# A change to a kernel

A Trainium2 kernel in raw Bass. Each change is traced through the code before it is run; then its result is given, and at the end why.

## The inputs

From the reference program:

~~~python
kernel_name = 'mk_metaformer_d1_conv_nhwc128_321da1'
~~~

The reference program's inputs, by name, type and shape:

~~~text
x: float32 [16, 128, 128, 128]
L0_conv_wq: float32 [128, 128]
L0_conv_bq: float32 [128]
L0_conv_wk: float32 [128, 128]
L0_conv_bk: float32 [128]
L0_conv_wv: float32 [128, 128]
L0_conv_bv: float32 [128]
L0_conv_wo: float32 [128, 128]
L0_conv_bo: float32 [128]
L0_conv_gamma: float32 [128]
L0_conv_beta: float32 [128]
L0_ffn_gate_w: float32 [64, 128]
L0_ffn_gate_b: float32 [64]
L0_ffn_weight1: float32 [64, 129, 512]
L0_ffn_weight2: float32 [64, 513, 128]
~~~

## The kernel

This version passes the check below. Parts that the changes do not touch are left out, as marked.

~~~python
from contextlib import ExitStack
import concourse.bass as bass
from concourse import mybir
F32 = mybir.dt.float32
U32 = mybir.dt.uint32
ALU = mybir.AluOpType
ACT = mybir.ActivationFunctionType
AX = mybir.AxisListType.X
P = 128
W = 128
TI = 4
NI = P // TI
IC = 4
NK = NI // IC
TC = TI * IC
CW = TC * W
IW = TI * W
XR = 4
NO = 3
HEADS = 8
E = 64
K = 8
EPS_C, EPS_O, EPS_T = 1e-6, 1e-5, 1e-5
SI = 8
NS = NI // SI
SW = SI * TI // 2 * P
HID = 512
HC = HID // P
L_LOAD, L_BNA, L_STA, L_U, L_TRU, L_UT, L_GRAM = 0, 6, 10, 11, 17, 18, 19
S_MUT, S_G, S_A1, S_ATT, S_WP, S_MT = 49, 51, 52, 53, 55, 56
L_MY, L_BNO, L_N, L_GB = 57, 58, 59, 60
L_BNZ, L_STZ, L_STORE = 67, 71, 66
# ... lines 33 to 44 stand in the diff
    with ExitStack() as ctx:
        def sb(name, shape, dt=F32):
            return ctx.enter_context(nc.sbuf_tensor(name, shape, dt))
        def bank(name):
            return ctx.enter_context(nc.psum_tensor(name, [P, 512], F32))
        def sem(name):
            return ctx.enter_context(nc.semaphore(name))
        U = sb("U", [P, 2, NK, CW])
        xa = sb("xa", [P, XR, CW])
        UT = sb("UT", [P, 2, IW])
        zT = sb("zT", [P, 2, IW])
        Ls = sb("Ls", [P, 2, TI * E])
        LTS = sb("LTS", [P, 2, SW])
        ident = sb("ident", [P, P])
# ... lines 59 to 78 left out
        stO = sb("stO", [P, 2, TI, 3])
# ... lines 80 to 82 left out
        CD = sb("CD", [P, 2, 2 * NS * K + NS])
        CI = sb("CI", [P, 2, NS * K], U32)
        NM = sb("NM", [P, 2, NS])
        ci = sb("ci", [P, 2, NS * K], U32)
        soff = sb("soff", [P, NS * K])
        XV = sb("XV", [P, 2, NS * K]); XT = sb("XT", [P, 2, NS * K]); XS = sb("XS", [P, 2, NS])
        tv = sb("tv", [P, K]); tp = sb("tp", [P, K], U32); tpf = sb("tpf", [P, K]); ng = sb("ng", [P, 1])
        pos = sb("pos", [P, 2 * NS * K])
        hot = sb("hot", [P, K, 2 * NS * K])
        tok8 = sb("tok8", [P, K]); e8 = sb("e8", [P, K]); eL = sb("eL", [P, 2, NS])
        sm = sb("sm", [P, 2 + 2 * NS])
# ... lines 94 to 108 stand in the diff
                return v.rearrange("p (a b) -> p a b", a=dims[0])
# ... lines 110 to 138 stand in the diff
        O = [bank(f"O{i}") for i in range(NO)]
        L, MB = LM[:, 0:TI * E], LM[:, TI * E:512]
        s_const = sem("s_const"); s_iota = sem("s_iota"); s_setup = sem("s_setup"); s_wtp = sem("s_wtp"); s_wtc = sem("s_wtc")
        s_x = [sem(f"s_x{i}") for i in range(XR)]
        s_acc = [sem(f"s_acc{i}") for i in range(2 * NK)]
        s_store = [sem(f"s_store{i}") for i in range(2 * NK)]
        s_setup_dve = sem("s_setup_dve")
        names = ("a_bn a_var a_ln a_rstd a_mu u_ready tru ut_ready gram mut muts g g_copied a1 a1s att att_s "
                 "nmx pexp prs p_ready wp wps mt mt_ready my o_bn o_var o_ln o_r o_rs n_done pool_g gb "
# ... lines 148 to 158 stand in the diff
            return c if it is None else it * 2 + c
        def cnt(b, per, extra):
            c, it = b
            base = c * per + extra
            return base if it is None else it * (2 * per) + base
        def item(b, t, lag, per=1):
            c, it = b
            off, i = divmod(t - lag, NI)
# ... lines 167 to 172 stand in the diff
        def dma_uses(b, extra=0):
            c, it = b
            base = 16 * (c // 2 + 1 + extra)
            return base if it is None else it * 16 + base
        def bodies(eng, body):
            for c in range(LOOP0):
                body((c, None))
            with eng.Fori(0, LOOPS) as it:
                body((LOOP0, it))
                body((LOOP0 + 1, it))
            for c in range(NB, LAST):
# ... lines 184 to 186 left out
        def utile(b, i, j):
            o = (i % IC) * IW + j * W
            return U[:, b[0] % 2, i // IC, o:o + W]
# ... lines 190 to 194 left out
        def _(sp):
# ... lines 196 to 204 left out
            def body(b):
                for t in range(NI):
                    if r := item(b, t, L_LOAD, IC):
                        a, k = r
                        wait(sp, S["u_ready"], cnt(a, NK, k - XR + 1))
                        bv = val(a)
                        sp.dma_start(xa[:, k % XR:k % XR + 1, :],
                                     x_v[:, bass.ds(bv, 1), k * CW:(k + 1) * CW]).then_inc(s_x[k % XR], 16)
                    if r := item(b, t, L_STORE, IC):
                        a, k = r
                        n = a[0] % 2 * NK + k
                        wait(sp, s_acc[n], dma_uses(a))
                        bv = val(a)
# ... lines 218 to 223 stand in the diff
            sp.dma_start(b1s, w1[:, W, :]).then_inc(s_bias, 16)
            sp.dma_start(b2s, w2[:, HID, :]).then_inc(s_bias, 16)
            def weights(e, n, s, first):
                if not first:
                    sp.wait_ge(R_["o"], n - WR + 1)
                sp.dma_start(wring[:, s:s + 1, 0:HID], w1v[0:W, bass.ds(e, 1), :]).then_inc(s_w[s], 16)
                sp.dma_start(wring[:, s, HID:2 * HID].rearrange("p (a c o) -> p a c o", a=1, c=HC),
                             w2v[:, bass.ds(e, 1), :, :]).then_inc(s_w[s], 16)
            for s in range(WR):
                weights(s, s, s, True)
# ... lines 234 to 241 stand in the diff
            gp.memset(ident[:, :], 0.0).then_inc(s_iota, 1)
            gp.memset(mask[:, :], 0.0).then_inc(s_iota, 1)
            gp.memset(pick[:, :, :], 0.0).then_inc(s_iota, 1)
            pool.wait_ge(s_iota, 3)
            gp.affine_select(out=ident[:, :], in_=ident[:, :], compare_op=ALU.not_equal, fill=1.0, base=0,
                             pattern=[[-1, P]], channel_multiplier=1).then_inc(s_iota, 1)
            hd = P // HEADS
            mv = mask[:, :].rearrange("p (h d) -> p h d", d=hd)
            gp.affine_select(out=mv, in_=mv, compare_op=ALU.is_ge, fill=-1e30, base=0,
                             pattern=[[-hd, HEADS], [0, hd]], channel_multiplier=1).then_inc(s_iota, 1)
            for g in range(2):
                pv = pick[:, g, :].rearrange("p (r e) -> p r e", r=2)
                gp.affine_select(out=pv, in_=pv, compare_op=ALU.not_equal, fill=1.0, base=-g * E,
                                 pattern=[[0, 2], [-1, E]], channel_multiplier=1).then_inc(s_iota, 1)
            pool.wait_ge(s_iota, 7)
            gp.affine_select(out=mv, in_=mv, compare_op=ALU.is_ge, fill=-1e30, base=hd - 1,
                             pattern=[[hd, HEADS], [0, hd]], channel_multiplier=-1).then_inc(s_iota, 1)
            for g in range(2):
                pool.wait_ge(s_iota, 8 + g)
                gp.iota(soff[g * E:(g + 1) * E, :].rearrange("p (s k) -> p s k", k=K),
                        pattern=[[2 * SI * TI // 2, NS], [0, K]], base=g, channel_multiplier=0,
                        allow_small_or_imprecise_dtypes=True).then_inc(s_iota, 1)
            pool.wait_ge(s_iota, 10)
            gp.iota(pos[:, :], pattern=[[1, 2 * NS * K]], base=0, channel_multiplier=0,
                    allow_small_or_imprecise_dtypes=True).then_inc(s_iota, 1)
# ... lines 267 to 272 stand in the diff
                        a, k = r
                        pool.wait_ge(S["a_rstd"], cnt(a, NK, k + 1))
                        wait(pool, S["trz"], cnt(a, NI, IC * k + IC - 2 * NI))
                        wait(pool, s_store[a[0] % 2 * NK + k], dma_uses(a, -1))
                        gp.tensor_tensor(chunk(a, k).rearrange("p (h w) -> p h w", w=W),
                                         xa[:, k % XR, :].rearrange("p (h w) -> p h w", w=W),
                                         rA[:, k % 2, :].unsqueeze(2).to_broadcast([P, TC, W]),
                                         ALU.mult).then_inc(S["u_ready"], 1)
                    if r := item(b, t, L_GB):
                        a, i = r
                        if i % 2 == 1:
                            p = i // 2
                            pool.wait_ge(S["n_done"], cnt(a, NI, i + 1))
                            o = p % 2 * 2 * IW
                            v = chunk(a, i // IC)[:, o:o + 2 * IW].rearrange("p (h w) -> p h w", w=W)
                            gp.tensor_tensor(v, v, gam_b, ALU.mult).then_inc(S["pool_g"], 1)
                            pool.wait_ge(S["pool_g"], cnt(a, NI // 2, p + 1))
                            gp.tensor_tensor(v, v, bet_b, ALU.add).then_inc(S["gb"], 1)
                            if p % 2 == 1:
                                k = i // IC
                                pool.wait_ge(S["gb"], cnt(a, NI // 2, p + 1))
                                bv = val(a)
# ... lines 295 to 331 stand in the diff
        def _(act):
            sc = nc.scalar
            sc.preload_act_table_set("natural_log_exp_and_others")
            def body(b):
                for t in range(NI):
                    if r := item(b, t, L_UT):
                        a, i = r
                        act.wait_ge(S["tru"], cnt(a, NI, i + 1))
                        wait(act, S["gram"], cnt(a, NI, i - 1))
                        sc.activation(UT[:, i % 2, :], T0[:, :], ACT.Copy).then_inc(S["ut_ready"], 1)
                    if r := item(b, t, L_ZT):
                        a, i = r
# ... lines 344 to 356 stand in the diff
                        sc.activation(sO[:, i % 2, :], vO[:, i % 2, :], ACT.Ln).then_inc(S["o_ln"], 1)
                        act.wait_ge(S["o_ln"], cnt(a, NI, i + 1))
                        sc.activation(rO[:, i % 2, :], sO[:, i % 2, :], ACT.Exp, scale=-0.5).then_inc(S["o_r"], 1)
                    if r := item(b, t, L_LTE):
                        a, i = r
                        act.wait_ge(S["tr2"], cnt(a, NI, i + 1))
                        s = i // SI
                        if i % SI == 0:
                            wait(act, S["seg_exp"], cnt(a, NS, s - 1))
# ... lines 366 to 371 stand in the diff
                        sc.activation(sA[:, :], vA[:, :], ACT.Ln).then_inc(S["a_ln"], 1)
                        act.wait_ge(S["a_ln"], cnt(a, NK, k + 1))
                        sc.activation(rA[:, k % 2, :], sA[:, :], ACT.Exp, scale=-0.5).then_inc(S["a_rstd"], 1)
                    if r := item(b, t, L_STZ, IC):
                        a, k = r
                        act.wait_ge(S["z_var"], cnt(a, NK, k + 1))
                        sc.activation(sZ[:, :], vZ[:, :], ACT.Ln).then_inc(S["z_ln"], 1)
                        act.wait_ge(S["z_ln"], cnt(a, NK, k + 1))
                        sc.activation(rZ[:, k % 2, :], sZ[:, :], ACT.Exp, scale=-0.5).then_inc(S["z_r"], 1)
                    if r := item(b, t, L_EXP, SI):
                        a, s = r
                        act.wait_ge(S["seg_nm"], cnt(a, NS, s + 1))
                        sc.activation(LTS[:, s % 2, :], LTS[:, s % 2, :], ACT.Exp, bias=NM[:, a[0] % 2, s:s + 1],
                                      accum_out=CD[:, a[0] % 2, 2 * NS * K + s:2 * NS * K + s + 1]).then_inc(S["seg_exp"], 1)
                    if (r := item(b, t, S_ATT, NI)):
                        a, _ = r
                        act.wait_ge(S["nmx"], cnt(a, 1, 1))
                        sc.activation(At[:, :], At[:, :], ACT.Exp, bias=mx[:, 0:1],
                                      accum_out=mx[:, 1:2]).then_inc(S["pexp"], 1)
                    if (r := item(b, t, S_TEXP, NI)):
                        a, _ = r
# ... lines 393 to 421 stand in the diff
            pe.wait_ge(s_iota, 7)
            pe.wait_ge(s_const, NCONST)
            for n, i in enumerate((0, 1, 3)):
                last = te.transpose(T0[:, n * P:(n + 1) * P], nat[:, i, :], ident[:, :])
            last.then_inc(s_wtp, 1)
            pe.wait_ge(s_setup, 1)
            te.transpose(L[:, 0:E], gwn[:, 1, :], ident[0:E, 0:E]).then_inc(s_wtp, 1)
            pe.wait_ge(s_wtc, 2)
            def product(a, i):
                if i == 0:
                    pe.wait_ge(S["mt_ready"], cnt(a, 1, 1))
                wait(pe, S["n_done"], cnt(a, NI, i - NO + 1 if i >= NO else i - 1))
# ... lines 434 to 436 left out
            def body(b):
                for t in range(NI):
                    if (r := item(b, t, L_MY)) and r[1] >= 2:
                        product(*r)
                    if r := item(b, t, L_GRAM):
# ... lines 442 to 445 left out
                        for j in range(TI):
                            v = UT[:, i % 2, j * W:(j + 1) * W]
                            last = te.matmul(G[:, 0:P], v, v, start=(i == 0 and j == 0), stop=False)
# ... lines 449 to 496 left out
                    if r := item(b, t, L_TR2):
# ... lines 498 to 500 left out
                        for j in range(TI // 2):
                            last = te.transpose(LT[:, j * P:(j + 1) * P], Ls[:, i % 2, j * P:(j + 1) * P], ident[:, :])
                        last.then_inc(S["tr2"], 1)
                    if r := item(b, t, L_LOG):
# ... lines 505 to 511 left out
                        for j in range(TI):
                            last = te.matmul(L[:, j * E:(j + 1) * E], zT[:, i % 2, j * W:(j + 1) * W], gwT[:, :],
                                             start=True, stop=True)
                        last.then_inc(S["lg"], 1)
                    if r := item(b, t, L_TRZ):
                        a, i = r
                        if i % IC == 0:
                            pe.wait_ge(s_acc[a[0] % 2 * NK + i // IC], dma_uses(a))
                        wait(pe, S["zt_ready"], cnt(a, NI, i))
                        for j in range(TI):
                            last = te.transpose(T1[:, j * W:(j + 1) * W], utile(a, i, j), ident[:, :])
# ... lines 523 to 575 stand in the diff
            dve.wait_ge(s_const, NCONST)
            chain = [0]
            def link(ins):
# ... lines 579 to 581 left out
            link(ve.tensor_scalar(hbk[:, :], bqk[:, 1, :], float(HW), None, ALU.mult))
            link(ve.tensor_reduce(gws[:, 0:1], gwn[:, 0, :], AX, ALU.add))
            link(ve.tensor_scalar(gws[:, 1:2], gws[:, 0:1], 1.0 / W, None, ALU.mult))
            ve.tensor_scalar(gwn[:, 1, :], gwn[:, 0, :], gws[:, 1:2], None, ALU.subtract).then_inc(s_setup, 1)
            dve.wait_ge(s_wtp, 1)
            ve.tensor_copy(wT[:, :, :], T0[:, 0:3 * P].rearrange("p (n f) -> p n f", n=3)).then_inc(s_wtc, 1)
# ... lines 588 to 590 left out
            def body(b):
                for t in range(NI):
# ... lines 593 to 596 left out
                    if r := item(b, t, L_BNO):
                        a, i = r
                        dve.wait_ge(S["my"], cnt(a, NI, i + 1))
                        for n in range(TI // 2):
                            last = ve.bn_stats(stO[:, i % 2, 2 * n:2 * n + 2, :].rearrange("p n s -> p (n s)"), pair(O[i % NO], n))
# ... lines 602 to 612 left out
                    if (r := item(b, t, S_TOP, NI)):
# ... lines 614 to 631 left out
                        M = 2 * NS * K
# ... lines 633 to 670 left out
                    if r := item(b, t, L_BNA):
                        a, i = r
                        k = i // IC
                        if i % IC == 0:
                            c, it = a
                            base = 16 * (2 * c + k // XR + 1)
                            dve.wait_ge(s_x[k % XR], base if it is None else it * 64 + base)
                            wait(dve, S["a_mu"], cnt(a, NK, k - 1))
                        for n in range(TI // 2):
                            j = i % IC * TI + 2 * n
                            last = ve.bn_stats(stA[:, k % 2, j:j + 2, :].rearrange("p n s -> p (n s)"), pair(xa[:, k % XR, :], j // 2))
                        last.then_inc(S["a_bn"], 1)
                    if r := item(b, t, L_STA, IC):
                        a, k = r
# ... lines 685 to 690 stand in the diff
                        if i % IC == 0:
                            dve.wait_ge(s_acc[a[0] % 2 * NK + k], dma_uses(a))
                        for n in range(TI // 2):
                            j = i % IC * TI + 2 * n
                            last = ve.bn_stats(stZ[:, k % 2, j:j + 2, :].rearrange("p n s -> p (n s)"), pair(chunk(a, k), j // 2))
                        last.then_inc(S["z_bn"], 1)
                    if r := item(b, t, L_STZ, IC):
# ... lines 698 to 707 stand in the diff
                        dve.wait_ge(S["lt_done"], cnt(a, NI, SI * s + SI))
                        if s == 0:
                            wait(dve, S["cross"], cnt(a, 1, -1))
                        dve.sem_inc(S["tick"], 1)
                        ve.max(CD[:, q, s * K:(s + 1) * K], LTS[:, s % 2, :]).then_inc(S["seg_v"], 1)
                    if (r := item(b, t, L_MAXI, SI)):
# ... lines 714 to 716 left out
                        dve.sem_inc(S["tick"], 1)
                        ve.max_index(CI[:, q, s * K:(s + 1) * K], CD[:, q, s * K:(s + 1) * K], LTS[:, s % 2, :]).then_inc(S["seg_i"], 1)
                        ve.tensor_scalar(NM[:, q, s:s + 1], CD[:, q, s * K:s * K + 1], -1.0, None, ALU.mult).then_inc(S["seg_nm"], 1)
# ... lines 720 to 730 left out
                    if (r := item(b, t, S_TOP + 1, NI)):
                        a, _ = r
                        M = 2 * NS * K
                        dve.wait_ge(S["t1"], cnt(a, 4, 4))
                        xt = XT[:, :, :].rearrange("p g n -> p (g n)").unsqueeze(1).to_broadcast([P, K, M])
# ... lines 736 to 738 left out
                    if (r := item(b, t, S_FIN, NI)):
                        a, _ = r
                        dve.wait_ge(S["texp"], cnt(a, 1, 1))
                        ve.tensor_tensor(sm[:, 2:2 + 2 * NS], eL[:, :, :].rearrange("p g n -> p (g n)"),
                                         XS[:, :, :].rearrange("p g n -> p (g n)"), ALU.mult).then_inc(S["t2"], 1)
                        dve.wait_ge(S["t2"], cnt(a, 5, 3))
                        ve.tensor_reduce(sm[:, 0:1], sm[:, 2:2 + 2 * NS], AX, ALU.add).then_inc(S["t2"], 1)
# ... lines 746 to 748 left out
                        bv = val(a)
                        for g in range(2):
                            h = slice(g * E, (g + 1) * E)
# ... lines 752 to 824 stand in the diff
    import numpy as np
    import concourse.bacc as bacc
    from concourse.bass_utils import run_bass_kernel_spmd as run
# ... lines 828 to 838 left out
~~~

## The check

Each version is built for the chip and then run in the instruction-level simulator with its race detector on. The run must end, and the outputs must be finite and agree with the reference within bounds. A version can fail by a data race, a semaphore race, a deadlock, NaN or inf, wrong values, a read of memory that it has not written, or a refusal by the build. The simulator fills memory that was never written with NaN and refuses most reads of bytes that still belong to an earlier tile. The race detector takes semaphore waits and drains, with what follows from them, as order. Queue order serves between TensorE's matmuls and transposes, except in the row-tile case below; on another engine it does not order a compute instruction's write after an earlier compute instruction's read, whatever the distance. It also counts as data races, when nothing orders them, two engines on one PSUM bank and 32-partition quadrant, reads included; two matmuls from different row tiles of one tiling mode into one bank and quadrant; and two Pool instructions in which different Q7 cores both read or both write the same 16 partitions, the cores being counted from each operand's start partition. A wait on an engine's compute instruction covers its earlier compute instructions. Most reads of SBUF or PSUM bytes last written under another tensor's name are refused, padding included.

## Change 1, to the kernel above

~~~diff
--- before.py
+++ after.py
@@ -33,12 +33,14 @@
 L_TRZ, L_ZT, L_LOG, L_SC, L_TR2, L_LTE = 70, 71, 72, 73, 73, 74
 L_MAX, L_MAXI, L_EXP = 82, 86, 87
 S_CAND, S_CROSS, S_TOP, S_TEXP, S_FIN = 111, 112, 112, 114, 115
+S_GATH, S_POOL, STEP = 70, 72, 1
 def program(nc, x, wq, bq, wk, bk, wv, wo, gamma, beta, gate_w, gate_b, w1, w2, out):
     NB = x.shape[0]
     HW = x.shape[2] * x.shape[3]
     SCALE = float(HW) ** -0.5
     LOOP0, LOOPS = 4, (NB - 4) // 2
-    LAST = NB + (S_FIN + NI - 1) // NI
+    LAST = NB + 3
+    assert LAST * NI > S_FIN + (NB - 1) * NI and LAST * NI > NB * NI + S_POOL + STEP * (NB - 1)
     x_v = x.rearrange("b c h w -> c b (h w)")
     out_v = out.rearrange("b c h w -> c b (h w)")
     rows_v = out.rearrange("b c h w -> (b c h) w")
@@ -94,15 +96,15 @@
         top8 = sb("top8", [P, K])
         TV = sb("TV", [P, NB * 4])
         TK = sb("TK", [P, NB * 4])
-        TKG = sb("TKG", [P, NB * 4], U32)
-        room = U[:, :, :, :].rearrange("p a k n -> p (a k n)")
-        used = [0]
-        def place(*dims, dt=F32, parts=P):
+        halves = [U[:, h, :, :].rearrange("p k n -> p (k n)") for h in range(2)]
+        used = [0, 0]
+        def place(h, *dims, dt=F32, parts=P):
             n = 1
             for d in dims:
                 n *= d
-            v = room[0:parts, used[0]:used[0] + n]
-            used[0] += n
+            assert used[h] + n <= NK * CW, (h, used)
+            v = halves[h][0:parts, used[h]:used[h] + n]
+            used[h] += n
             if dt is not F32:
                 v = v.bitcast(dt)
             if len(dims) == 2:
@@ -110,29 +112,29 @@
             if len(dims) == 3:
                 return v.rearrange("p (a b c) -> p a b c", a=dims[0], b=dims[1])
             return v
-        Q = place(NB, 4 * P, parts=E)
-        before = place(4, 4 * P)
-        EQ = place(2, 4, 4 * P)
-        D = place(2, 4 * P)
-        R = place(2, 4, W)
-        RC = place(2, 4, W)
-        fold = place(E)
-        FV = place(2, 4, E)
-        FW = place(2, 4, E)
-        allone = place(P)
-        tvb = place(2, 4); tkb = place(2, 4); wvb = place(2, 4); nfirst = place(2, 4)
-        idx = place(2, 4, dt=U32); idxs = place(NB * 4, dt=U32); idxq = place(2, 4, dt=U32)
-        boff = place(NB, 4); tkg_f = place(NB * 4)
-        stR = place(2, 4, 3); vR = place(2, 4); sR = place(2, 4); rR = place(2, 4)
-        junk = place(4 * P)
-        sel = place(E, NB, parts=E)
-        b1s = place(HID, parts=E); b2s = place(W, parts=E)
-        PT = place(E, NB)
-        HT = place(2, HC * NB)
-        OT = place(NB, E)
-        OB = place(2, E); OE = place(2, W, parts=E); QB = place(2, 4 * P, parts=E); C = place(2, 4 * P)
+        EQ = place(0, NB, 4, P)
+        D = place(0, 2, 4, P)
+        first = place(0, 2, 4, P)
+        before = place(0, P)
+        fold = place(0, E)
+        FW = place(0, 2, 4, E)
+        allone = place(0, P)
+        wvb = place(0, 2, 4); nfirst = place(0, 2, 4)
+        idx = place(0, NB, 4, dt=U32)
+        idxs = place(0, NB, 4, dt=U32)
+        rowf = place(0, NB, 4); boff = place(0, NB)
+        stR = place(0, 2, 4, 3); vR = place(0, 2, 4); sR = place(0, 2, 4); rR = place(0, 2, 4)
+        PT = place(0, E, NB)
+        b1s = place(1, HID, parts=E); b2s = place(1, W, parts=E)
+        b1T = place(1, HC, E); b2T = place(1, E)
+        HB = place(1, 2, HC * NB); HT = place(1, 2, HC * NB)
+        OT = place(1, NB, 2, E)
+        V = place(1, 2, 4, W)
+        CS = 4
+        C = place(1, CS, 4, W)
         WR = 8
-        wring = xa[:, :, :].rearrange("p a (b n) -> p (a b) n", n=2 * HID)
+        wring = place(1, WR, 2 * HID)
+        R = xa[:, :, :].rearrange("p a (b j w) -> p (a b) j w", j=4, w=W)
         w1v = w1.rearrange("e d h -> d e h")
         w2v = w2[:, 0:HID, :].rearrange("e (c p) o -> p e c o", p=P)
         T0, T1, G, LM, LT = (bank(n) for n in ("T0", "T1", "G", "LM", "LT"))
@@ -148,11 +150,11 @@
                  "z_bn z_var z_ln z_r trz zt_ready lg l_scaled tr2 lt_done seg_v seg_i seg_nm seg_exp "
                  "tick c1 cand cross crossed t1 t2 texp fin").split()
         S = {n: sem("s_" + n) for n in names}
-        s_tail = sem("s_tail"); s_prep = sem("s_prep"); s_bias = sem("s_bias"); s_tkg = sem("s_tkg")
-        s_rows = [sem("s_rows0"), sem("s_rows1")]; s_sc = [sem("s_sc0"), sem("s_sc1")]
+        s_tail = sem("s_tail"); s_prep = sem("s_prep"); s_bias = sem("s_bias")
+        s_rows = [sem(f"s_rows{i}") for i in range(4)]; s_sc = [sem(f"s_sc{i}") for i in range(CS)]
         s_w = [sem(f"s_w{i}") for i in range(WR)]
-        tnames = ("cols idx diag row eq eqn fv qmm q_done cn cnf idxs rbn rvar rln rr cen wv fw pmm p_done "
-                  "h ht o ot ob obt oe qb cmm c tick_pe tick_pool").split()
+        tnames = ("rowf idx diag row eq fst nf idxs rbn rvar rln rr wv cen fw pmm p_done "
+                  "bt btc h hb ht o ot xt v cmm c").split()
         R_ = {n: sem("r_" + n) for n in tnames}
         def val(b):
             c, it = b
@@ -167,6 +169,10 @@
             if it is None and not 0 <= c + off < NB:
                 return None
             return ((c + off, it), i // per) if i % per == 0 else None
+        def late(b, t, start):
+            c, it = b
+            n, rest = divmod((c - NB) * NI + t - start, STEP)
+            return n if it is None and rest == 0 and 0 <= n < NB else None
         def wait(eng, s, value):
             if not (isinstance(value, int) and value <= 0):
                 eng.wait_ge(s, value)
@@ -218,6 +224,7 @@
                         sp.dma_start(out_v[:, bass.ds(bv, 1), k * CW:(k + 1) * CW],
                                      U[:, a[0] % 2, k:k + 1, :]).then_inc(s_store[n], 16)
             bodies(sp, body)
+            sp.wait_ge(S["trz"], NB * NI)
             for n in range(2 * NK):
                 sp.wait_ge(s_store[n], 16 * (NB // 2))
             sp.sem_inc(s_tail, 1)
@@ -234,8 +241,8 @@
             with sp.Fori(1, E // WR) as g:
                 for s in range(WR):
                     weights(g * WR + s, g * WR + s, s, False)
-            for q in range(2):
-                sp.wait_ge(s_sc[q], 64 * (NB // 2))
+            for q in range(CS):
+                sp.wait_ge(s_sc[q], 64 * (NB // CS))
         @block.gpsimd
         def _(pool):
             gp = nc.gpsimd
@@ -267,6 +274,22 @@
             pool.wait_ge(s_const, NCONST)
             gam_b = gam[:, :].unsqueeze(1).to_broadcast([P, 2 * TI, W])
             bet_b = bet[:, :].unsqueeze(1).to_broadcast([P, 2 * TI, W])
+            def gather(n):
+                if n == 0:
+                    pool.wait_ge(s_tail, 1)
+                    gp.memset(before, 1.0).then_inc(s_prep, 1)
+                    gp.memset(allone, 1.0).then_inc(s_prep, 1)
+                    gp.iota(boff, pattern=[[HW, NB]], base=0, channel_multiplier=0,
+                            allow_small_or_imprecise_dtypes=True).then_inc(s_prep, 1)
+                    pool.wait_ge(s_prep, 3)
+                    gp.affine_select(out=before, in_=before, compare_op=ALU.is_gt, fill=0.0,
+                                     base=0, pattern=[[-1, P]], channel_multiplier=1).then_inc(s_prep, 1)
+                pool.wait_ge(R_["idx"], n + 1)
+                wait(pool, R_["rbn"], n - 3)
+                for j in range(4):
+                    gp.indirect_dma_start(out=R[:, n, j, :], out_offset=None, in_=rows_v,
+                                          in_offset=bass.IndirectOffsetOnAxis(ap=idx[:, n, j:j + 1], axis=0),
+                                          ).then_inc(s_rows[n % 4], 16)
             def body(b):
                 for t in range(NI):
                     if r := item(b, t, L_U, IC):
@@ -295,37 +318,20 @@
                                 gp.dma_start(U[:, a[0] % 2, k:k + 1, :],
                                              x_v[:, bass.ds(bv, 1), k * CW:(k + 1) * CW],
                                              accum_op=ALU.add).then_inc(s_acc[a[0] % 2 * NK + k], 16)
+                    if (n := late(b, t, S_GATH)) is not None:
+                        gather(n)
             bodies(pool, body)
-            pool.wait_ge(s_tail, 1)
-            gp.memset(before, 1.0).then_inc(s_prep, 1)
-            gp.memset(sel, 0.0).then_inc(s_prep, 1)
-            gp.memset(allone, 1.0).then_inc(s_prep, 1)
-            pool.wait_ge(s_prep, 3)
-            gp.iota(boff, pattern=[[HW // W * P // P * W, NB], [0, 4]], base=0, channel_multiplier=0,
-                    allow_small_or_imprecise_dtypes=True).then_inc(s_prep, 1)
-            gp.affine_select(out=sel, in_=sel, compare_op=ALU.not_equal, fill=1.0, base=0,
-                             pattern=[[-1, E], [0, NB]], channel_multiplier=1).then_inc(s_prep, 1)
-            for j in range(4):
-                gp.affine_select(out=before[:, j, :], in_=before[:, j, :], compare_op=ALU.is_gt, fill=0.0,
-                                 base=P * j, pattern=[[-1, 4 * P]], channel_multiplier=1).then_inc(s_prep, 1)
-            with pool.Fori(0, NB // 2) as g:
-                for q in range(2):
-                    n = g * 2 + q
-                    pool.wait_ge(R_["idx"], n + 1)
-                    pool.sem_inc(R_["tick_pool"], 1)
-                    for j in range(4):
-                        gp.indirect_dma_start(out=R[:, q, j, :], out_offset=None, in_=rows_v,
-                                              in_offset=bass.IndirectOffsetOnAxis(ap=idx[:, q, j:j + 1], axis=0),
-                                              ).then_inc(s_rows[q], 16)
-            with pool.Fori(0, NB // 2) as g:
-                for q in range(2):
-                    n = g * 2 + q
-                    pool.wait_ge(R_["c"], n + 1)
-                    pool.sem_inc(R_["tick_pool"], 1)
-                    for j in range(4):
+            for g in range(0, NB, CS):
+                for j in range(4):
+                    for n in range(g, g + CS):
+                        q = n % CS
+                        if j == 0:
+                            pool.wait_ge(R_["c"], n + 1)
+                        else:
+                            pool.wait_ge(s_sc[q], (n // CS) * 64 + j * 16)
                         gp.indirect_dma_start(out=rows_v,
-                                              out_offset=bass.IndirectOffsetOnAxis(ap=idxq[:, q, j:j + 1], axis=0),
-                                              in_=C[:, q, j * P:(j + 1) * P], in_offset=None,
+                                              out_offset=bass.IndirectOffsetOnAxis(ap=idxs[:, n, j:j + 1], axis=0),
+                                              in_=C[:, q, j, :], in_offset=None,
                                               bounds_check=NB * P * P - 1, oob_is_err=False,
                                               compute_op=ALU.add).then_inc(s_sc[q], 16)
         @block.scalar
@@ -344,13 +350,6 @@
                         act.wait_ge(S["trz"], cnt(a, NI, i + 1))
                         wait(act, S["lg"], cnt(a, NI, i - 1))
                         sc.activation(zT[:, i % 2, :], T1[:, :], ACT.Copy).then_inc(S["zt_ready"], 1)
-                    if r := item(b, t, L_N):
-                        a, i = r
-                        act.wait_ge(S["o_rs"], cnt(a, NI, i + 1))
-                        for j in range(TI):
-                            last = sc.activation(utile(a, i, j), O[i % NO][:, j * W:(j + 1) * W], ACT.Identity,
-                                                 scale=rO[:, i % 2, j:j + 1], bias=mO[:, i % 2, j:j + 1])
-                        last.then_inc(S["n_done"], 1)
                     if r := item(b, t, L_BNO):
                         a, i = r
                         act.wait_ge(S["o_var"], cnt(a, NI, i + 1))
@@ -366,6 +365,13 @@
                         o = i % SI * TI * E
                         sc.activation(LTS[:, s % 2, o:o + TI * E], LT[:, 0:TI * E], ACT.Identity,
                                       bias=gb2[:, 0:1]).then_inc(S["lt_done"], 1)
+                    if r := item(b, t, L_N):
+                        a, i = r
+                        act.wait_ge(S["o_rs"], cnt(a, NI, i + 1))
+                        for j in range(TI):
+                            last = sc.activation(utile(a, i, j), O[i % NO][:, j * W:(j + 1) * W], ACT.Identity,
+                                                 scale=rO[:, i % 2, j:j + 1], bias=mO[:, i % 2, j:j + 1])
+                        last.then_inc(S["n_done"], 1)
                     if r := item(b, t, L_STA, IC):
                         a, k = r
                         act.wait_ge(S["a_var"], cnt(a, NK, k + 1))
@@ -393,29 +399,24 @@
                         act.wait_ge(S["t1"], cnt(a, 4, 4))
                         sc.activation(e8[:, :], tv[:, :], ACT.Exp, bias=ng[:, 0:1])
                         sc.activation(eL[:, :, :], XV[:, :, 0:NS * K:K], ACT.Exp, bias=ng[:, 0:1]).then_inc(S["texp"], 1)
+                    if (n := late(b, t, S_POOL)) is not None:
+                        act.wait_ge(R_["rvar"], n + 1)
+                        sc.activation(sR[:, n % 2, :], vR[:, n % 2, :], ACT.Ln).then_inc(R_["rln"], 1)
+                        act.wait_ge(R_["rln"], n + 1)
+                        sc.activation(rR[:, n % 2, :], sR[:, n % 2, :], ACT.Exp, scale=-0.5).then_inc(R_["rr"], 1)
+                    if (n := late(b, t, S_POOL + 1)) is not None:
+                        act.wait_ge(R_["pmm"], n + 1)
+                        sc.activation(PT[:, :, n:n + 1], O[n % 2][:, 0:E].unsqueeze(2), ACT.Copy).then_inc(R_["p_done"], 1)
             bodies(act, body)
-            with act.Fori(0, NB // 2) as g:
-                for q in range(2):
-                    n = g * 2 + q
-                    act.wait_ge(R_["rvar"], n + 1)
-                    sc.activation(sR[:, q, :], vR[:, q, :], ACT.Ln).then_inc(R_["rln"], 1)
-                    act.wait_ge(R_["rln"], n + 1)
-                    sc.activation(rR[:, q, :], sR[:, q, :], ACT.Exp, scale=-0.5).then_inc(R_["rr"], 1)
-                    act.wait_ge(R_["qmm"], n + 1)
-                    sc.activation(Q[:, bass.ds(n, 1), :], O[q][0:E, :].unsqueeze(1), ACT.Copy).then_inc(R_["q_done"], 1)
-                    act.wait_ge(R_["pmm"], n + 1)
-                    sc.activation(PT[:, :, bass.ds(n, 1)], (L, LT)[q][:, 0:E].unsqueeze(2), ACT.Copy).then_inc(R_["p_done"], 1)
             with act.Fori(0, E // 2) as g:
                 for q in range(2):
                     n = g * 2 + q
-                    act.wait_ge(R_["h"], n + 1)
-                    sc.activation(HT[:, q, :], (G, O[2])[q][:, 0:HC * NB], ACT.Gelu).then_inc(R_["ht"], 1)
-            with act.Fori(0, NB // 2) as g:
-                for q in range(2):
-                    n = g * 2 + q
-                    act.wait_ge(R_["cmm"], n + 1)
-                    act.wait_ge(R_["qb"], n + 1)
-                    sc.activation(C[:, q, :], O[q][:, :], ACT.Copy).then_inc(R_["c"], 1)
+                    act.wait_ge(R_["hb"], n + 1)
+                    sc.activation(HT[:, q, :], HB[:, q, :], ACT.Gelu).then_inc(R_["ht"], 1)
+            for n in range(NB):
+                act.wait_ge(R_["cmm"], n + 1)
+                wait(act, s_sc[n % CS], n // CS * 64)
+                sc.activation(C[:, n % CS, :, :].rearrange("p j w -> p (j w)"), O[n % 2][:, :], ACT.Copy).then_inc(R_["c"], 1)
         @block.tensor
         def _(pe):
             te = nc.tensor
@@ -523,53 +524,58 @@
                         last.then_inc(S["trz"], 1)
                     if (r := item(b, t, L_MY)) and r[1] < 2:
                         product(*r)
+                    if (n := late(b, t, S_POOL)) is not None:
+                        pe.wait_ge(R_["diag"], n + 1)
+                        te.matmul(O[2][:, :], allone, D[:, n % 2, :, :].rearrange("p j w -> p (j w)"),
+                                  start=True, stop=True).then_inc(R_["row"], 1)
+                    if (n := late(b, t, S_POOL + 1)) is not None:
+                        pe.wait_ge(R_["fw"], n + 1)
+                        wait(pe, R_["p_done"], n - 1)
+                        for j in range(4):
+                            last = te.matmul(O[n % 2][:, 0:E], R[:, n, j, :], FW[:, n % 2, j, :], start=(j == 0), stop=(j == 3))
+                        last.then_inc(R_["pmm"], 1)
             bodies(pe, body)
-            pe.wait_ge(s_prep, 9)
             pe.wait_ge(s_bias, 32)
-            with pe.Fori(0, NB // 2) as g:
-                for q in range(2):
-                    n = g * 2 + q
-                    pe.wait_ge(R_["diag"], n + 1)
-                    te.matmul((T0, T1)[q][:, :], allone, D[:, q, :], start=True, stop=True).then_inc(R_["row"], 1)
-                    pe.wait_ge(R_["fv"], n + 1)
-                    for j in range(4):
-                        last = te.matmul(O[q][0:E, :], FV[:, q, j, :], EQ[:, q, j, :], start=(j == 0), stop=(j == 3))
-                    last.then_inc(R_["qmm"], 1)
-                    pe.wait_ge(R_["fw"], n + 1)
-                    for j in range(4):
-                        last = te.matmul((L, LT)[q][:, 0:E], RC[:, q, j, :], FW[:, q, j, :], start=(j == 0), stop=(j == 3))
-                    last.then_inc(R_["pmm"], 1)
+            for c in range(HC):
+                te.transpose(G[:, c * E:(c + 1) * E], b1s[:, c * P:(c + 1) * P], ident[0:E, 0:E])
+            te.transpose(G[:, HC * E:(HC + 1) * E], b2s, ident[0:E, 0:E]).then_inc(R_["bt"], 1)
+            pe.wait_ge(R_["btc"], 1)
             pe.wait_ge(R_["p_done"], NB)
-            def experts(g):
+            def hidden(n, s, uses):
+                pe.wait_ge(s_w[s], uses)
+                for c in range(HC):
+                    last = te.matmul((G, O[2])[s % 2][:, c * NB:(c + 1) * NB], wring[:, s, c * P:(c + 1) * P],
+                                     PT[:, bass.ds(n, 1), :], start=True, stop=True)
+                last.then_inc(R_["h"], 1)
+            def output(n, s):
+                pe.wait_ge(R_["ht"], n + 1)
+                wait(pe, R_["ot"], n - 1)
+                for c in range(HC):
+                    last = te.matmul((T0, T1)[s % 2][:, 0:NB], wring[:, s, HID + c * P:HID + (c + 1) * P],
+                                     HT[:, s % 2, c * NB:(c + 1) * NB], start=(c == 0), stop=(c == HC - 1))
+                last.then_inc(R_["o"], 1)
+            hidden(0, 0, 32)
+            for s in range(1, WR):
+                hidden(s, s, 32)
+                output(s - 1, s - 1)
+            with pe.Fori(1, E // WR) as g:
                 for s in range(WR):
-                    q = s % 2
-                    n = g * WR + s
-                    pe.wait_ge(s_w[s], g * 32 + 32)
-                    for c in range(HC):
-                        h = (G, O[2])[q][:, c * NB:(c + 1) * NB]
-                        te.matmul(h, wring[:, s, c * P:(c + 1) * P], PT[:, bass.ds(n, 1), :], start=True, stop=False)
-                        last = te.matmul(h, b1s[:, c * P:(c + 1) * P], sel[:, bass.ds(n, 1), :], start=False, stop=True)
-                    last.then_inc(R_["h"], 1)
-                    pe.wait_ge(R_["ht"], n + 1)
-                    wait(pe, R_["ot"], n - 1)
-                    for c in range(HC):
-                        te.matmul((T0, T1)[q][:, 0:NB], wring[:, s, HID + c * P:HID + (c + 1) * P],
-                                  HT[:, q, c * NB:(c + 1) * NB], start=(c == 0), stop=False)
-                    te.matmul((T0, T1)[q][:, 0:NB], b2s, sel[:, bass.ds(n, 1), :], start=False, stop=True).then_inc(R_["o"], 1)
-            experts(0)
-            with pe.Fori(1, E // WR) as g:
-                experts(g)
-            with pe.Fori(0, NB // 2) as g:
-                for q in range(2):
-                    n = g * 2 + q
-                    pe.wait_ge(R_["ob"], n + 1)
-                    pe.sem_inc(R_["tick_pe"], 1)
-                    te.transpose((T0, T1)[q][0:E, 0:P], OB[:, q, :], ident[:, :]).then_inc(R_["obt"], 1)
-                    pe.wait_ge(R_["qb"], n + 1)
-                    for j in range(4):
-                        last = te.matmul(O[q][:, j * P:(j + 1) * P], QB[:, q, j * P:(j + 1) * P], OE[:, q, :],
-                                         start=True, stop=True)
-                    last.then_inc(R_["cmm"], 1)
+                    hidden(g * WR + s, s, g * 32 + 32)
+                    output(g * WR + s - 1, (s - 1) % WR)
+            output(E - 1, WR - 1)
+            pe.wait_ge(R_["ot"], E)
+            def turn(n):
+                te.transpose((T0, T1)[n % 2][:, 0:P], OT[:, n, :, :].rearrange("p g e -> p (g e)"), ident[:, :]).then_inc(R_["xt"], 1)
+            turn(0)
+            for n in range(NB):
+                if n + 1 < NB:
+                    wait(pe, R_["v"], n)
+                    turn(n + 1)
+                pe.wait_ge(R_["v"], n + 1)
+                wait(pe, R_["c"], n - 1)
+                for j in range(4):
+                    last = te.matmul(O[n % 2][:, j * P:(j + 1) * P], EQ[:, n, j, :], V[:, n % 2, j, :], start=True, stop=True)
+                last.then_inc(R_["cmm"], 1)
         @block.vector
         def _(dve):
             ve = nc.vector
@@ -685,6 +691,10 @@
                         dve.wait_ge(S["a_bn"], cnt(a, NI, IC * k + IC))
                         wait(dve, S["u_ready"], cnt(a, NK, k - 1))
                         ve.tensor_scalar(vA[:, :], stA[:, k % 2, :, 2], 1.0 / W, EPS_C, ALU.mult, ALU.add).then_inc(S["a_var"], 1)
+                    if r := item(b, t, L_BNO):
+                        a, i = r
+                        dve.wait_ge(S["o_r"], cnt(a, NI, i + 1))
+                        ve.scalar_tensor_tensor(mO[:, i % 2, :], stO[:, i % 2, :, 1], -1.0, rO[:, i % 2, :], ALU.mult, ALU.mult).then_inc(S["o_rs"], 1)
                     if r := item(b, t, L_BNZ):
                         a, i = r
                         k = i // IC
@@ -698,10 +708,6 @@
                         a, k = r
                         dve.wait_ge(S["z_bn"], cnt(a, NI, IC * k + IC))
                         ve.tensor_scalar(vZ[:, :], stZ[:, k % 2, :, 2], 1.0 / W, EPS_T, ALU.mult, ALU.add).then_inc(S["z_var"], 1)
-                    if r := item(b, t, L_BNO):
-                        a, i = r
-                        dve.wait_ge(S["o_r"], cnt(a, NI, i + 1))
-                        ve.scalar_tensor_tensor(mO[:, i % 2, :], stO[:, i % 2, :, 1], -1.0, rO[:, i % 2, :], ALU.mult, ALU.mult).then_inc(S["o_rs"], 1)
                     if r := item(b, t, L_MAX, SI):
                         a, s = r
                         q = a[0] % 2
@@ -752,73 +758,75 @@
                             ve.tensor_scalar(TV[h, bass.ds(bv * 4, 4)], e8[h, g * 4:g * 4 + 4], sm[h, 1:2], None, ALU.mult)
                             last = ve.tensor_copy(TK[h, bass.ds(bv * 4, 4)], tok8[h, g * 4:g * 4 + 4])
                         last.then_inc(S["fin"], 1)
+                    if (n := late(b, t, S_GATH)) is not None:
+                        if n == 0:
+                            dve.wait_ge(s_prep, 4)
+                            ve.tensor_tensor(fold, ident[:, 0:E], ident[:, E:2 * E], ALU.add)
+                        dve.wait_ge(S["fin"], n + 1)
+                        ve.tensor_scalar(rowf[:, n, :], TK[:, n * 4:n * 4 + 4], boff[:, n:n + 1], None, ALU.add).then_inc(R_["rowf"], 1)
+                        dve.wait_ge(R_["rowf"], n + 1)
+                        ve.tensor_copy(idx[:, n, :], rowf[:, n, :]).then_inc(R_["idx"], 1)
+                    if (n := late(b, t, S_POOL)) is not None:
+                        q = n % 2
+                        ve.tensor_tensor(D[:, q, :, :], ident[:, :].unsqueeze(1).to_broadcast([P, 4, P]),
+                                         TK[:, n * 4:n * 4 + 4].unsqueeze(2).to_broadcast([P, 4, P]), ALU.mult).then_inc(R_["diag"], 1)
+                        dve.wait_ge(s_rows[n % 4], n // 4 * 64 + 64)
+                        for m in range(2):
+                            last = ve.bn_stats(stR[:, q, 2 * m:2 * m + 2, :].rearrange("p n s -> p (n s)"),
+                                               R[:, n, 2 * m:2 * m + 2, :].rearrange("p h w -> p w h"))
+                        last.then_inc(R_["rbn"], 1)
+                        dve.wait_ge(R_["rbn"], n + 1)
+                        ve.tensor_scalar(vR[:, q, :], stR[:, q, :, 2], 1.0 / W, EPS_T, ALU.mult, ALU.add).then_inc(R_["rvar"], 1)
+                        ve.tensor_tensor(R[:, n, :, :], R[:, n, :, :], stR[:, q, :, 1].unsqueeze(2).to_broadcast([P, 4, W]),
+                                         ALU.subtract).then_inc(R_["cen"], 1)
+                        dve.wait_ge(R_["rr"], n + 1)
+                        ve.tensor_tensor(wvb[:, q, :], TV[:, n * 4:n * 4 + 4], rR[:, q, :], ALU.mult).then_inc(R_["wv"], 1)
+                        dve.wait_ge(R_["wv"], n + 1)
+                        wait(dve, R_["pmm"], n - 1)
+                        ve.tensor_tensor(FW[:, q, :, :], fold.unsqueeze(1).to_broadcast([P, 4, E]),
+                                         wvb[:, q, :].unsqueeze(2).to_broadcast([P, 4, E]), ALU.mult).then_inc(R_["fw"], 1)
+                    if (n := late(b, t, S_POOL + 1)) is not None:
+                        q = n % 2
+                        dve.wait_ge(R_["row"], n + 1)
+                        ve.tensor_tensor(EQ[:, n, :, :], O[2][:, :].rearrange("p (j w) -> p j w", j=4),
+                                         TK[:, n * 4:n * 4 + 4].unsqueeze(2).to_broadcast([P, 4, P]), ALU.is_equal).then_inc(R_["eq"], 1)
+                        dve.wait_ge(R_["eq"], n + 1)
+                        ve.tensor_tensor(first[:, q, :, :], EQ[:, n, :, :], before.unsqueeze(1).to_broadcast([P, 4, P]),
+                                         ALU.mult).then_inc(R_["fst"], 1)
+                        dve.wait_ge(R_["fst"], n + 1)
+                        ve.tensor_reduce(nfirst[:, q, :], first[:, q, :, :], AX, ALU.add).then_inc(R_["nf"], 1)
+                        dve.wait_ge(R_["nf"], 2 * n + 1)
+                        ve.tensor_scalar(nfirst[:, q, :], nfirst[:, q, :], 0.5, float(1 << 20), ALU.is_gt, ALU.mult).then_inc(R_["nf"], 1)
+                        dve.wait_ge(R_["nf"], 2 * n + 2)
+                        ve.tensor_tensor(idxs[:, n, :], nfirst[:, q, :], rowf[:, n, :], ALU.add).then_inc(R_["idxs"], 1)
             bodies(dve, body)
-            dve.wait_ge(s_tail, 1)
-            dve.wait_ge(s_prep, 9)
-            ve.tensor_tensor(fold, ident[:, 0:E], ident[:, E:2 * E], ALU.add).then_inc(s_tkg, 1)
-            dve.wait_ge(S["fin"], NB)
-            ve.tensor_tensor(tkg_f, TK[:, :], boff.rearrange("p a b -> p (a b)"), ALU.add).then_inc(s_tkg, 1)
-            dve.wait_ge(s_tkg, 2)
-            ve.tensor_copy(TKG[:, :], tkg_f).then_inc(s_tkg, 1)
-            dve.wait_ge(s_tkg, 3)
-            with dve.Fori(0, NB // 2) as g:
-                for q in range(2):
-                    n = g * 2 + q
-                    ve.tensor_copy(tvb[:, q, :], TV[:, bass.ds(n * 4, 4)])
-                    ve.tensor_copy(tkb[:, q, :], TK[:, bass.ds(n * 4, 4)]).then_inc(R_["cols"], 1)
-                    ve.tensor_copy(idx[:, q, :], TKG[:, bass.ds(n * 4, 4)]).then_inc(R_["idx"], 1)
-                    dve.wait_ge(R_["cols"], n + 1)
-                    for j in range(4):
-                        last = ve.tensor_scalar(D[:, q, j * P:(j + 1) * P], ident[:, :], tkb[:, q, j:j + 1], None, ALU.mult)
-                    last.then_inc(R_["diag"], 1)
-                    for j in range(4):
-                        ve.tensor_scalar(FV[:, q, j, :], fold, tvb[:, q, j:j + 1], None, ALU.mult)
-                    dve.wait_ge(R_["row"], n + 1)
-                    for j in range(4):
-                        last = ve.tensor_scalar(EQ[:, q, j, :], (T0, T1)[q][:, :], tkb[:, q, j:j + 1], None, ALU.is_equal)
-                    last.then_inc(R_["fv"], 1)
-                    dve.wait_ge(R_["fv"], n + 1)
-                    for j in range(4):
-                        ve.tensor_tensor_reduce(junk, EQ[:, q, j, :], before[:, j, :], 1.0, 0.0, ALU.mult, ALU.add,
-                                                nfirst[:, q, j:j + 1]).then_inc(R_["cn"], 1)
-                        dve.wait_ge(R_["cn"], n * 4 + j + 1)
-                    ve.tensor_scalar(nfirst[:, q, :], nfirst[:, q, :], 0.5, float(1 << 20), ALU.is_gt, ALU.mult).then_inc(R_["cnf"], 1)
-                    dve.wait_ge(R_["cnf"], n + 1)
-                    ve.tensor_tensor(idxs[:, bass.ds(n * 4, 4)], nfirst[:, q, :], tkg_f[:, bass.ds(n * 4, 4)], ALU.add).then_inc(R_["idxs"], 1)
-                    dve.wait_ge(s_rows[q], g * 64 + 64)
-                    for m in range(2):
-                        last = ve.bn_stats(stR[:, q, 2 * m:2 * m + 2, :].rearrange("p n s -> p (n s)"),
-                                           R[:, q, 2 * m:2 * m + 2, :].rearrange("p h w -> p w h"))
-                    last.then_inc(R_["rbn"], 1)
-                    dve.wait_ge(R_["rbn"], n + 1)
-                    ve.tensor_scalar(vR[:, q, :], stR[:, q, :, 2], 1.0 / W, EPS_T, ALU.mult, ALU.add).then_inc(R_["rvar"], 1)
-                    ve.tensor_tensor(RC[:, q, :, :], R[:, q, :, :], stR[:, q, :, 1].unsqueeze(2).to_broadcast([P, 4, W]), ALU.subtract)
-                    dve.wait_ge(R_["rr"], n + 1)
-                    ve.tensor_tensor(wvb[:, q, :], tvb[:, q, :], rR[:, q, :], ALU.mult).then_inc(R_["wv"], 1)
-                    dve.wait_ge(R_["wv"], n + 1)
-                    for j in range(4):
-                        last = ve.tensor_scalar(FW[:, q, j, :], fold, wvb[:, q, j:j + 1], None, ALU.mult)
-                    last.then_inc(R_["fw"], 1)
-            with dve.Fori(0, E // 2) as g:
-                for q in range(2):
-                    n = g * 2 + q
-                    dve.wait_ge(R_["o"], n + 1)
-                    ve.tensor_copy(OT[:, :, bass.ds(n, 1)], (T0, T1)[q][:, 0:NB].unsqueeze(2)).then_inc(R_["ot"], 1)
-            dve.wait_ge(R_["ot"], E)
-            dve.wait_ge(R_["q_done"], NB)
-            dve.wait_ge(R_["idxs"], NB)
-            def spread(g):
-                for q in range(2):
-                    n = g * 2 + q
-                    wait(dve, s_sc[q], g * 64)
-                    ve.tensor_copy(OB[:, q:q + 1, :], OT[:, bass.ds(n, 1), :]).then_inc(R_["ob"], 1)
-                    ve.tensor_copy(idxq[:, q, :], idxs[:, bass.ds(n * 4, 4)])
-                    ve.tensor_copy(QB[:, q:q + 1, :], Q[:, bass.ds(n, 1), :])
-                    dve.wait_ge(R_["obt"], n + 1)
-                    ve.tensor_copy(OE[:, q, :], (T0, T1)[q][0:E, 0:P]).then_inc(R_["qb"], 1)
-            spread(0)
-            with dve.Fori(1, NB // 2) as g:
-                spread(g)
+            dve.wait_ge(R_["bt"], 1)
+            ve.tensor_copy(b1T, G[:, 0:HC * E].rearrange("p (c e) -> p c e", e=E))
+            ve.tensor_copy(b2T, G[:, HC * E:(HC + 1) * E]).then_inc(R_["btc"], 1)
+            dve.wait_ge(R_["btc"], 1)
+            def hidden(n, s):
+                dve.wait_ge(R_["h"], n + 1)
+                ve.tensor_tensor(HB[:, s % 2, :].rearrange("p (c b) -> p c b", b=NB),
+                                 (G, O[2])[s % 2][:, 0:HC * NB].rearrange("p (c b) -> p c b", b=NB),
+                                 b1T[:, :, bass.ds(n, 1)].to_broadcast([P, HC, NB]), ALU.add).then_inc(R_["hb"], 1)
+            def output(n, s):
+                dve.wait_ge(R_["o"], n + 1)
+                ve.tensor_tensor(OT[:, :, :, bass.ds(n, 1)],
+                                 (T0, T1)[s % 2][:, 0:NB].unsqueeze(2).unsqueeze(3).to_broadcast([P, NB, 2, 1]),
+                                 b2T[:, bass.ds(n, 1)].unsqueeze(2).unsqueeze(3).to_broadcast([P, NB, 2, 1]), ALU.add).then_inc(R_["ot"], 1)
+            hidden(0, 0)
+            hidden(1, 1)
+            output(0, 0)
+            with dve.Fori(1, E // 2) as g:
+                for s in range(2):
+                    hidden(g * 2 + s, s)
+                    output(g * 2 + s - 1, 1 - s)
+            output(E - 1, 1)
+            for n in range(NB):
+                dve.wait_ge(R_["xt"], n + 1)
+                wait(dve, R_["cmm"], n - 1)
+                ve.tensor_tensor(V[:, n % 2, :, :], (T0, T1)[n % 2][:, 0:P].unsqueeze(1).to_broadcast([P, 4, W]),
+                                 TV[:, n * 4:n * 4 + 4].unsqueeze(2).to_broadcast([P, 4, W]), ALU.mult).then_inc(R_["v"], 1)
 _INS = ["x", "L0_conv_wq", "L0_conv_bq", "L0_conv_wk", "L0_conv_bk", "L0_conv_wv", "L0_conv_wo", "L0_conv_gamma",
         "L0_conv_beta", "L0_ffn_gate_w", "L0_ffn_gate_b", "L0_ffn_weight1", "L0_ffn_weight2"]
 def kernel(**inputs):
~~~

### Trace

1. The diff, in order.
- Constants: S_GATH=70, S_POOL=72, STEP=1. LAST becomes NB+3, with an assert.
- Tail buffers are now placed in two halves of U. R now covers `xa` in 16 slots, and `wring` moves into half 1.
- Semaphores: four `s_rows`, four `s_sc`, and new r_ names. `late` gives the tail item for a step.
- SP waits `trz` before `s_tail`, and its final `s_sc` waits change.
- Pool: `gather(n)` runs inside the body. The scatter loop is unrolled and uses `idxs`.
- ACT: L_N moves after L_LTE. Pooling steps join the body, Gelu reads HB, and C is a ring of four.
- PE: row and pooling matmuls join the body (banks O[2], O[n%2]). Bias transposes go to G, followed by the expert loops and `turn`.
- DVE: the `mO` block moves before BNZ. `late` blocks are added, then biases, OT and V.

2. Steps and assert. R needs a slot per batch, `xa` gives 4*4=16, and O columns and slices fit NB=16. With d = (c-NB)*32+t, three trailing bodies give d=0..95. The last FIN is at d=115-32=83, the last gather at 85 and the last POOL+1 at 73+15=88. For c below NB, n is negative, and inside Fori `it` is not None, so `late` returns None. Every item is emitted once.

3. Space, in floats per half (limit 8*2048=16384). Half 0: EQ 8192, D 1024, first 1024, before 128, fold 64, FW 512, allone 128, a few hundred small ones, PT 1024, about 12400. Half 1: biases 512+128, transposed 256+64, HB and HT 256, OT 2048, V 1024, C 2048, wring 8192, about 14500. Both fit.

4. Do the overlays hit live U or `xa`? SP waits `S["trz"], NB * NI` and all stores before `s_tail`. The last trz is at d=69 and the last store at d=62. Pool's memsets follow `s_tail`, and DVE's first tail write follows `s_prep` 4. The z_bn reads of U are ordered to SP only through PE's logit waits, which are left out; no guess is made. The `xa` readers ended near d=3, and the stores follow from them.

5. Moved main-loop blocks. ACT's L_N now follows LTE, which waits on tr2 from lag 73, one step earlier. PE's `product(i+2)` needs n_done of at least i, supplied by the previous step. DVE's `mO` waits on `o_r`, which ACT issues before LTE. No cycle appears.

6. Gather semaphores. gather(4) adds to `s_rows[0]` and first waits rbn>=1. DVE issued bn_stats(0) after s_rows[0]>=64, so the two groups of 64 never mix. For n=5, rbn>=2 does the same for slot 1. At the last item, 15, rbn>=12 closes it for slot 3. DVE does rbn(n-4) at d=68+n, before gather(n) at 70+n, so nothing stalls.

7. Pooling buffers with q=n%2. stR: the overwrite at n follows DVE's own wait wv>=n-1, which came after cen(n-2). vR: rr>=n-1 was waited. rR: ACT's wait rvar>=n+1 names an instruction after wvb(n-2). FW: `wait(dve, R_["pmm"], n - 1)` covers PE's read of n-2. D: DVE waited row>=n-1 at EQ(n-2), one step earlier. `fold` precedes the rowf wait. These close.

8. Bank O[2], the only single-buffered piece. Writer on PE in late S_POOL: `pe.wait_ge(R_["diag"], n + 1)` then `te.matmul(O[2][:, :], allone, ...)`, incrementing row. Reader on DVE in late S_POOL+1: `dve.wait_ge(R_["row"], n + 1)` then `ve.tensor_tensor(EQ[:, n, :, :], O[2][:, :]...`. Does anything hold row(n) until EQ(n-1) has read?
- d=72: DVE issues D(0), diag=1. PE writes row 0 to O[2], row=1.
- d=73: DVE runs POOL(1) before POOL+1(0). D(1) comes first and raises diag to 2. DVE then waits on s_rows[1], rbn, rr and wv, and only afterwards reaches EQ(0).
- d=73 on PE: row(1) comes first and waits only diag>=2. It writes all 512 columns of O[2].
- Earlier PE waits at d=72 involve only diag>=1.

So row(1) starts while EQ(0) has not even been issued.

9. Could another semaphore close that? PE does not wait on `eq`, `fst` or `idxs` in this region. Its `fw` wait comes after row(1) in its queue, and fw(0) precedes EQ(0) on DVE anyway. The `p_done` wait concerns O[n%2]. DVE's wait row>=1 covers row(0) only. At n=8, diag 9 is raised before EQ(7), with the same gap. At n=15 the same holds for EQ(14). Only EQ(15), at d=88, has no following write. In the other direction DVE has no wait for row(1) before EQ(0). The read and the write are therefore unordered in both directions, in one bank and the same quadrants. The Trainium skill's PSUM page says that two engines on one bank and quadrant at once raise a collision and mostly give the reader wrong data.

10. Remaining places. Pooling banks O[0] and O[1]: p_done>=n-1 orders ACT's read of n-2 before the rewrite. Expert banks: output(n) waits ot>=n-1. hidden(n) rewrites (G, O[2])[n%2] after output(n-2)'s ht>=n-1, which follows hb(n-2). V waits cmm>=n-1. C waits s_sc at n//4*64. In the scatter, each next column waits for the previous one of that slot. No cycle was found.

11. Weighing. The O[2] hazard is present for every n from 1 to 15 on every schedule: PE's write needs only a diag increment that precedes the read on DVE. Values would also be wrong, since EQ(0) would usually compare against row 1, but the race detector would meet the unordered pair first. No shape or operand that would stop the build stands out. The forecast is a data race on PSUM bank O[2] between the row matmul and the EQ comparison.

Verdict before the run: it fails with a data race (chance of passing: 4 in 100).

### Result

The version failed with a data race.

~~~text
PsumBankConflict: PSUM bank conflict (core 0): DVE READ(O2) and the earlier PE WRITE(O2) both use PSUM bank 7, partitions 0-31, and nothing orders them: the earlier instruction is PE instruction #9876 and engine DVE is only synchronized with PE instructions through #9875.
Prior Instruction I-12015 :  PE Matmult wait:S[r_diag]>=2 out=[dt.float32@O2_set:[[512, 128], [1, 512]]] in=[dt.float32@U_set+8704:[[32768, 128], [1, 512]], dt.float32@U_set+10944:[[32768, 128], [1, 128]]] start_tensor_calc=True stop_tensor_calc=True tile_size=(128, 128) tile_position=(0, 0)  update:S[r_row]++1
Current Instruction I-16634 : DVE TensorTensor wait:S[r_row]>=1 out=[dt.float32@U_set:[[32768, 128], [1, 512]]] in=[dt.float32@O2_set:[[512, 128], [1, 512]], dt.float32@TK_set:[[64, 128], [1, 4], [0, 128]]] op=AluOpType.is_equal  update:S[r_eq]++1
~~~

## Trying a fix

Step 8 of the trace found this fault. I-12015, waiting `r_diag>=2`, is row(1) writing O2; I-16634, waiting `r_row>=1`, is EQ(0) reading it. DVE is synchronized only through PE #9875, before #9876. Row(n) must wait for n counts of `eq`.

~~~diff
--- before.py
+++ after.py
@@ -527,4 +527,5 @@
                     if (n := late(b, t, S_POOL)) is not None:
                         pe.wait_ge(R_["diag"], n + 1)
+                        wait(pe, R_["eq"], n)
                         te.matmul(O[2][:, :], allone, D[:, n % 2, :, :].rearrange("p j w -> p (j w)"),
                                   start=True, stop=True).then_inc(R_["row"], 1)
~~~

Row(n) now starts only after EQ(n-1) has left O[2], and EQ(n-1) still waits for row(n-1) alone. No cycle appears: before EQ(n-1), DVE needs `rr`, `pmm` only to n-1, and row(n-1), all supplied without row(n). `hidden(1)` later rewrites O[2] after `btc`, which follows EQ(15). The semaphore exists already and no space is added. The chief risk is a second fault in the rewritten expert or scatter parts, which the first one hid. Chance of passing: 77 in 100.

The patched version passed the check.

The patched version passed, so the run bears out the missing wait; it was not run on a chip. The patch cures the fault. It gives up overlap: row(n), and pmm(n-1) behind it, now wait for EQ(n-1).

"Row(n) must wait for n counts of `eq`" is false as the only cure: placing DVE's S_POOL+1 block before its S_POOL block would let the `diag` wait cover EQ(n-1).

## Why change 1 failed

The deciding rule is the check's: one bank and quadrant, two engines, no order. By the PSUM page of the Trainium skill, an overlap on chip raises a collision and mostly corrupts the read. If the write ends first, `EQ(0)` compares with batch 1's tokens. A chip run would be exposed to harm; not run.

The starting kernel alternated `(T0, T1)[q]`, and PE waited `fv`, incremented by the comparison, before going on.

The trace in hindsight. The forecast before the first run was right; steps 8 and 9 decided it.

Step 8 is false in "Earlier PE waits at d=72 involve only diag>=1": it passes over TR2 of item 31, at 73+31-32=72, whose first lines are left out. The message shows that nothing there orders row(1) and EQ(0).

Step 4 is false in "ended near d=3": DVE's last `bn_stats` of `xa` is at 31+6-32=5, and Pool's last multiply reading it at 28+11-32=7. Both still precede the gathers at 70.

Step 9 is false in "Only EQ(15), at d=88, has no following write": PE's `hidden(s, s, 32)` at s=1 writes `O[2]` later. The `btc` wait orders it, since that DVE copy follows `EQ(15)`.

Step 5 is false for i=0 in "needs n_done of at least i, supplied by the previous step": `product(a, 2)` takes the `i - 1` branch and waits for a count of 1 within its batch. That is `L_N` of item 0, at 59+0=59, the same step as the product at 57+2=59. There is still no cycle, because LTE, which ACT now issues first, waits on tr2 from an earlier step.

Step 4 is also false in "only through PE's logit waits": printed lines order the z_bn reads to SP. The last trz waits for a `zt_ready` count of 31 within its batch. ACT issues zT of item 30, at 71+30-32=69, after its `L_STZ` block of chunk 7, at 71+28-32=67, which waits for `z_var` and so follows every z_bn. Step 11's wrong values are likely but not run.

To carry over. When a software-pipelined tail issues item n+1's producer signal before item n's consumer on the same engine, check that some wait orders the matmul refilling a shared PSUM bank after that bank's previous read, and not only after the writes of its own operands.
